# A change to a kernel

A Trainium2 kernel in Tile for eight cores. Each change is traced through the code before it is run; then its result is given, and at the end why.

## The inputs

From the reference program:

~~~python
kernel_name = 'mk_perceiver_d1_seqx_r4_1a2707'
~~~

The reference program's inputs, by name, type and shape, before any split over the cores:

~~~text
x: bfloat16 [4, 256, 256]
ctx_768: bfloat16 [4, 4096, 192]
L0_xattn_wq: bfloat16 [256, 256]
L0_xattn_bq: bfloat16 [256]
L0_xattn_wk: bfloat16 [256, 192]
L0_xattn_bk: bfloat16 [256]
L0_xattn_wv: bfloat16 [256, 192]
L0_xattn_bv: bfloat16 [256]
L0_xattn_wo: bfloat16 [256, 256]
L0_xattn_bo: bfloat16 [256]
L0_attn_w_qkv: bfloat16 [256, 768]
L0_attn_b_qkv: bfloat16 [768]
L0_attn_w_out: bfloat16 [256, 256]
L0_attn_b_out: bfloat16 [256]
L0_ffn_Wr: bfloat16 [256, 16]
L0_ffn_br: bfloat16 [16]
L0_ffn_W1: bfloat16 [16, 256, 1024]
L0_ffn_b1: bfloat16 [16, 1024]
L0_ffn_W2: bfloat16 [16, 1024, 256]
L0_ffn_b2: bfloat16 [16, 256]
~~~

## The kernel

This version passes the check below. Parts that the changes do not touch are left out, as marked.

~~~python
import numpy as np
import ml_dtypes
import concourse.bass as bass
import concourse.tile as tile
from concourse import mybir
BF = mybir.dt.bfloat16
F32 = mybir.dt.float32
AF = mybir.ActivationFunctionType
ALU = mybir.AluOpType
ALL = [list(range(8))]
EPS = 1e-5
SEL = 672
def input_shard_spec():
    b = ("core_a", "core_b")
    return {
        "x": (b, None, None),
        "ctx_768": (b, None, None),
        "L0_xattn_wq": ("hbm", None),
        "L0_xattn_bq": ("hbm",),
        "L0_xattn_wk": ("hbm", None),
        "L0_xattn_bk": ("hbm",),
# ... lines 22 to 37 stand in the diff
    for h in range(2):
        o = out[h]
        for s in range(160):
            half, d = (1 - h, s) if s < 32 else (h, s - 32)
            if s < 128:
                if d < 64:
                    o[half * 64 + d, s] = 1.0
                else:
                    o[half * 32 + d - 64, 128 + s] = 1.0
            else:
                o[half * 32 + d - 96, 256 + s - 128] = 1.0
            if half == 0:
                o[127 - d, 288 + s] = 1.0
            else:
                o[d, 448 + s] = 1.0
        r = np.arange(64)
        o[r, 608 + (63 - r if h == 0 else r)] = 1.0
    return np.concatenate([out[0], out[1]], axis=1)
def kernel(tc, ins, outs):
    nc = tc.nc
    out = outs[0]
    v, act, pe, pool = nc.vector, nc.scalar, nc.tensor, nc.gpsimd
    bf = ml_dtypes.bfloat16
    cst_d = nc.inline_tensor(_consts().astype(bf), name="cst_d")
    sel_d = nc.inline_tensor(_sels().astype(bf), name="sel_d")
    g = lambda n: ins[n]
    from contextlib import ExitStack
    with ExitStack() as st:
        W = st.enter_context(tc.sbuf_pool(name="wp", bufs=1))
        S = st.enter_context(tc.sbuf_pool(name="sp", bufs=1))
        early = tc.sbuf_pool(name="early", bufs=1)
        EP = early.__enter__()
        PS = st.enter_context(tc.psum_pool(name="ps", bufs=2))
        PA = st.enter_context(tc.psum_pool(name="pa", bufs=1))
        PM = st.enter_context(tc.psum_pool(name="pm", bufs=2))
        pid = nc.partition_id()
# ... lines 74 to 81 stand in the diff
        brow = W.tile([128, 128], BF, name="brow")
        b1n = W.tile([128, 128], BF, name="b1n")
        ctx_n = EP.tile([128, 32, 192], BF, name="ctx_n")
        ctx_v = g("ctx_768")[0].rearrange("(p k) d -> p k d", k=32)
        sel = W.tile([128, SEL], BF, name="sel")
        wo_n = W.tile([128, 2, 256], BF, name="wo_n")
        wqkv = W.tile([128, 2, 768], BF, name="wqkv")
        wout = W.tile([128, 2, 256], BF, name="wout")
        wr_b = W.tile([128, 2, 16], BF, name="wr_b")
        bo_b = W.tile([128, 256], BF, name="bo_b")
        bout_b = W.tile([64, 256], BF, name="bout_b")
        br_b = W.tile([64, 16], BF, name="br_b")
# ... lines 94 to 101 stand in the diff
        act.dma_start(out=cst[:], in_=cst_d[:, :])
        nc.sync.dma_start(out=wq_n[:], in_=g("L0_xattn_wq")[:, :])
        act.dma_start(out=brow[0:1, :], in_=g("L0_xattn_bq")[:].rearrange("(r p) -> r p", p=128))
        act.dma_start(out=brow[1:2, :], in_=g("L0_xattn_bk")[:].rearrange("(r p) -> r p", p=128))
        act.dma_start(out=brow[2:4, :], in_=g("L0_xattn_bv")[:].rearrange("(r p) -> r p", p=128))
        act.dma_start(out=brow[4:10, :], in_=g("L0_attn_b_qkv")[:].rearrange("(r p) -> r p", p=128))
        nc.sync.dma_start(out=wk_n[:], in_=g("L0_xattn_wk")[:, :])
        nc.sync.dma_start(out=wv_n[:], in_=g("L0_xattn_wv")[:, :])
        for c in range(8):
            nc.sync.dma_start(out=ctx_n[:, 4 * c:4 * c + 4, :], in_=ctx_v[:, 4 * c:4 * c + 4, :])
        nc.sync.dma_start(out=sel[:], in_=sel_d[:, bass.ds(par * SEL, SEL)])
        nc.sync.dma_start(out=wo_n[:], in_=g("L0_xattn_wo")[:, :].rearrange("(t p) d -> p t d", p=128))
        nc.sync.dma_start(out=wqkv[:], in_=g("L0_attn_w_qkv")[:, :].rearrange("(t p) d -> p t d", p=128))
        nc.sync.dma_start(out=wout[:], in_=g("L0_attn_w_out")[:, :].rearrange("(t p) d -> p t d", p=128))
        nc.sync.dma_start(out=wr_b[:], in_=g("L0_ffn_Wr")[:, :].rearrange("(t p) d -> p t d", p=128))
        nc.sync.dma_start(out=b1n[:], in_=g("L0_ffn_b1")[:, :].rearrange("e (m p) -> (e m) p", p=128))
        nc.sync.dma_start(out=b2n[0:16, :], in_=g("L0_ffn_b2")[:, :])
        nc.sync.dma_start(out=bo_b[:], in_=g("L0_xattn_bo")[:].unsqueeze(0).to_broadcast([128, 256]))
        nc.sync.dma_start(out=bout_b[:], in_=g("L0_attn_b_out")[:].unsqueeze(0).to_broadcast([64, 256]))
        nc.sync.dma_start(out=br_b[:], in_=g("L0_ffn_br")[:].unsqueeze(0).to_broadcast([64, 16]))
        W1s = [W1a[:, e] for e in range(12)]
        W2s = [W2a[:, e] for e in range(12)]
        def load_expert(e):
            nc.sync.dma_start(out=W1s[e], in_=g("L0_ffn_W1")[e].rearrange("(k p) h -> p k h", p=128))
            nc.sync.dma_start(out=W2s[e], in_=g("L0_ffn_W2")[e].rearrange("(m p) d -> p m d", p=128))
        for e in range(12):
            load_expert(e)
        ident = cst[:, 0:128]
# ... lines 130 to 135 stand in the diff
        pool.memset(V_t[:], 1.0)
        V2 = W.tile([128, 2, 16, 17], BF, name="V2")
        pool.memset(V2[:], 1.0)
        def rstd_of(var, n, w, name):
            r = S.tile([n, w, 1], F32, name=name)
            act.activation(out=r[:], in_=var, func=AF.Ln, bias=eps_t[0:n, :], scale=1.0)
            act.activation(out=r[:], in_=r[:], func=AF.Exp, scale=-0.5)
            return r
        def layernorm(src, n, dst, name):
            bs = S.tile([n, 6], F32, name=name + "_bs")
            mv = S.tile([n, 2], F32, name=name + "_mv")
            v.bn_stats(out=bs[:], in_=src)
            v.bn_aggr(out=mv[:], in_=bs[:])
            r = rstd_of(mv[:, 1:2].unsqueeze(1), n, 1, name + "_r")
            for d in (dst if isinstance(dst, (list, tuple)) else [dst]):
                v.tensor_scalar(out=d, in0=src, scalar1=mv[:, 0:1], scalar2=r[:, 0, :], op0=ALU.subtract, op1=ALU.mult)
        xh = EP.tile([128, 2, 256], BF, name="xh")
        bs1 = S.tile([128, 2, 6], F32, name="bs1")
        mv1 = S.tile([128, 2, 2], F32, name="mv1")
        for h in range(2):
            v.bn_stats(out=bs1[:, h, :], in_=x_t[:, h, :])
            v.bn_aggr(out=mv1[:, h, :], in_=bs1[:, h, :])
        r1 = rstd_of(mv1[:, :, 1:2], 128, 2, "r1")
        for h in range(2):
            v.tensor_scalar(out=xh[:, h, :], in0=x_t[:, h, :], scalar1=mv1[:, h, 0:1], scalar2=r1[:, h, :],
                            op0=ALU.subtract, op1=ALU.mult)
        bT_ps = misc([128, 128], BF)
        pe.transpose(out=bT_ps[:], in_=brow[:], identity=ident)
        bT = W.tile([128, 16], F32, name="bT")
        v.tensor_copy(out=bT[:], in_=bT_ps[:, 0:16])
        bTb = W.tile([128, 16], BF, name="bTb")
        v.tensor_copy(out=bTb[:], in_=bT_ps[:, 0:16])
        wq_ps = misc([128, 2, 128], BF)
        for k in range(2):
            pe.transpose(out=wq_ps[:, k, :], in_=wq_n[:, k * 128:(k + 1) * 128], identity=ident)
        wqT = EP.tile([128, 2, 128], BF, name="wqT")
        v.tensor_copy(out=wqT[:], in_=wq_ps[:])
        wkv_ps = misc([96, 4, 128], BF)
        for i, w in enumerate((wk_n, wv_n)):
            for k in range(2):
                pe.transpose(out=wkv_ps[:, 2 * i + k, :], in_=w[:, k * 96:(k + 1) * 96], identity=ident)
        wkvT = EP.tile([96, 4, 128], BF, name="wkvT")
        v.tensor_copy(out=wkvT[:], in_=wkv_ps[:])
        xT_ps = misc([128, 2, 256])
        first = True
        for k in range(2):
            for h in range(2):
                perm = flip if h == 0 else ident
                for base, d0, n in ((0, 0, 64), (128, 64, 32), (192, 96, 32)):
                    pe.matmul(xT_ps[:, k, base + h * n:base + h * n + n], lhsT=xh[:, h, k * 128:(k + 1) * 128],
                              rhs=perm[:, d0:d0 + n], start=True, stop=True)
        xT = EP.tile([128, 2, 256], BF, name="xT")
        v.tensor_copy(out=xT[:], in_=xT_ps[:])
        q_ps = misc([128, 256])
        for k in range(2):
            pe.matmul(q_ps[:], lhsT=wqT[:, k, :], rhs=xT[:, k, :], start=(k == 0), stop=(k == 1))
        QA = EP.tile([128, 4, 128], BF, name="QA")
        QB = EP.tile([128, 4, 64], BF, name="QB")
        QC = EP.tile([128, 8, 64], BF, name="QC")
        for Q, o, n, m, w in ((QA, 0, 128, bd4, 4), (QB, 128, 64, bd4, 4), (QC, 192, 64, bd, 8)):
            v.scalar_tensor_tensor(out=Q[:], in0=q_ps[:, o:o + n].unsqueeze(1).to_broadcast([128, w, n]),
                                   scalar=bT[:, 0:1], in1=m.unsqueeze(2).to_broadcast([128, w, n]),
                                   op0=ALU.add, op1=ALU.mult)
        KT = EP.tile([128, 4096], BF, name="KT")
        def proj(gi):
            t_ps = misc([96, 2, 4, 128], BF)
            for c in range(2):
                for kk in range(4):
                    pe.transpose(out=t_ps[:, c, kk, :], in_=ctx_n[:, gi * 4 + kk, c * 96:(c + 1) * 96], identity=ident)
            cT = EP.tile([96, 2, 512], BF, name="cT", bufs=2)
            v.tensor_copy(out=cT[:], in_=t_ps[:].rearrange("p c k n -> p c (k n)"))
            yield
            k_ps = misc([128, 512])
            for c in range(2):
                pe.matmul(k_ps[:], lhsT=wkvT[:, c, :], rhs=cT[:, c, :], start=(c == 0), stop=(c == 1))
            v.tensor_scalar(out=KT[:, gi * 512:(gi + 1) * 512], in0=k_ps[:], scalar1=bT[:, 1:2], scalar2=None, op0=ALU.add)
            yield
            v_ps = misc([128, 4, 128])
# ... lines 214 to 216 left out
                              start=(c == 0), stop=(c == 1))
            v.tensor_copy(out=V_t[:, gi * 4:gi * 4 + 4, :, 0:16].rearrange("p k i d -> p (k i) d"),
                          in_=v_ps[:].rearrange("p k (i d) -> p (k i) d", d=16))
            yield
        accs = [PA.tile([128, 512], F32, name="acc%d" % i) for i in range(2)]
        accA = [a[:, 0:136].rearrange("p (i d) -> p i d", d=17) for a in accs]
        accB = [a[:, 136:272].rearrange("p (j d) -> p j d", d=34) for a in accs]
        accC = accs[0][:, 272:408].rearrange("p (j d) -> p j d", d=34)
        started = [False, False]
        def av64(accX, cols, rhs, last):
            for kh in range(2):
                r = slice(64 * kh, 64 * kh + 64)
                pe.matmul(accX[kh], lhsT=cols[r], rhs=rhs[r], start=not started[kh], stop=last, skip_group_check=True)
                started[kh] = True
        def unit_A(kt):
            ps = PS.tile([128, 2, 512], F32, name="ps")
            for rr in range(2):
                r = slice(64 * rr, 64 * rr + 64)
                pe.matmul(ps[:, rr, :], lhsT=KT[r, kt * 128:(kt + 1) * 128],
                          rhs=QA[r].rearrange("p i q -> p (i q)"), start=True, stop=True)
            eS = EP.tile([128, 8, 128], BF, name="eS", bufs=4)
            act.activation(out=eS[:].rearrange("p i q -> p (i q)"), in_=ps[:].rearrange("p b n -> p (b n)"), func=AF.Exp)
            def av():
                for i in range(8):
                    av64([a[:, i, :] for a in accA], eS[:, i, :], V_t[:, kt, i, :], kt == 31)
            return av
        def unit_B(kt):
            ps = PS.tile([128, 2, 512], F32, name="ps")
            for b in range(2):
                for rr in range(2):
                    r = slice(64 * rr, 64 * rr + 64)
                    pe.matmul(ps[:, rr, 256 * b:256 * b + 256], lhsT=KT[r, (kt + b) * 128:(kt + b + 1) * 128],
                              rhs=QB[r].rearrange("p i q -> p (i q)"), start=True, stop=True)
            eS = EP.tile([128, 2, 2, 2, 128], BF, name="eS", bufs=4)
            act.activation(out=eS[:].rearrange("p r b j q -> p (r b j q)"), in_=ps[:].rearrange("p b n -> p (b n)"), func=AF.Exp)
            def av():
                for b in range(2):
                    for j in range(4):
                        av64([a[:, j, :] for a in accB], eS[:, j // 2, b, j % 2, :],
                             V_t[:, kt + b, 2 * j:2 * j + 2, :].rearrange("p i d -> p (i d)"), kt + b == 31)
            return av
        def unit_C(kt):
            ps = PS.tile([128, 2, 512], F32, name="ps")
            for b in range(2):
                pe.matmul(ps[:, b, :], lhsT=KT[:, (kt + b) * 128:(kt + b + 1) * 128],
                          rhs=QC[:].rearrange("p i q -> p (i q)"), start=True, stop=True)
            eS = EP.tile([128, 2, 4, 128], BF, name="eS", bufs=4)
            act.activation(out=eS[:].rearrange("p b j q -> p (b j q)"), in_=ps[:].rearrange("p b n -> p (b n)"), func=AF.Exp)
            def av():
                for b in range(2):
                    for j in range(4):
                        pe.matmul(accC[:, j, :], lhsT=eS[:, b, j, :],
# ... lines 269 to 280 stand in the diff
                p()
        def chain(*gens):
            for ge in gens:
                yield from ge
        for gi in range(2):
            for _ in proj(gi):
                pass
        def proj_rest():
            for gi in range(2, 8):
                for _ in proj(gi):
                    yield
                    yield
        def gather(mine, every):
            with tc.collective(replica_groups=ALL, shared_outs=[every], sems=1) as cc:
                (recv,) = cc.sems
                cc.remote_dma_broadcast_einops(every, mine, remote_sem=recv, repeat="R p f -> S p R f")
                cc.wait_inc(recv, 16, acquire=[every])
        def normalize(accX, n, dst):
            if n == 128:
                r = S.tile([128, 8, 1], F32, name="rA")
                v.reciprocal(out=r[:], in_=accX[:, :, 16:17])
                v.tensor_tensor(out=dst.rearrange("p (i d) -> p i d", d=16), in0=accX[:, :, 0:16],
                                in1=r[:].to_broadcast([128, 8, 16]), op=ALU.mult)
            else:
                r = S.tile([128, 4, 2], F32, name="rB")
                v.reciprocal(out=r[:], in_=accX.rearrange("p j (i d) -> p j i d", d=17)[:, :, :, 16])
                dd = dst.rearrange("p (j i d) -> p j i d", i=2, d=16)
                for i in range(2):
                    v.tensor_tensor(out=dd[:, :, i, :], in0=accX[64 * i:64 * i + 64, :, 17 * i:17 * i + 16],
                                    in1=r[64 * i:64 * i + 64, :, i:i + 1].to_broadcast([64, 4, 16]), op=ALU.mult)
        orderf = W.tile([64, 64], F32, name="orderf")
        woT = W.tile([128, 2, 256], BF, name="woT")
        b1T = W.tile([128, 16, 8], BF, name="b1T")
# ... lines 314 to 320 stand in the diff
            v.tensor_copy(out=wr_f[:], in_=wr_b[:])
            v.tensor_copy(out=identf[:], in_=ident)
            yield
            wo_ps = misc([128, 2, 256], BF)
            for t in range(2):
                for o in range(2):
                    pe.transpose(out=wo_ps[:, t, o * 128:(o + 1) * 128], in_=wo_n[:, o, t * 128:(t + 1) * 128], identity=ident)
            v.tensor_copy(out=woT[:], in_=wo_ps[:])
            b1T_ps = misc([128, 128], BF)
            pe.transpose(out=b1T_ps[:], in_=b1n[:], identity=ident)
            v.tensor_copy(out=b1T[:].rearrange("p e m -> p (e m)"), in_=b1T_ps[:])
            v.tensor_scalar(out=nb1[:].rearrange("p e m -> p (e m)"), in0=b1T_ps[:], scalar1=-1.0, scalar2=None, op0=ALU.mult)
            yield
# ... lines 334 to 340 stand in the diff
            v.tensor_tensor(out=ab[:], in0=ab_ps[:], in1=bout_b[:], op=ALU.add)
            yield
        units = []
        for kt in range(0, 32, 2):
            units += [lambda kt=kt: unit_A(kt), lambda kt=kt: unit_A(kt + 1), lambda kt=kt: unit_B(kt)]
        run(units, chain(proj_rest(), later_weights()))
        oE_m = W.tile([128, 256], BF, name="oE_m")
        oE_all = W.tile([128, 8, 256], BF, name="oE_all", tag="every", bufs=2)
        pool.memset(oE_m[:], 0.0)
        accS = S.tile([128, 272], F32, name="accS")
        v.tensor_copy(out=accS[:], in_=accs[1][:, 0:272])
        v.tensor_tensor(out=accS[:], in0=accs[0][:, 0:272], in1=accS[:], op=ALU.add)
        normalize(accS[:, 0:136].rearrange("p (i d) -> p i d", d=17), 128, oE_m[:, 0:128])
        normalize(accS[:, 136:272].rearrange("p (j d) -> p j d", d=34), 64, oE_m[0:64, 128:256])
        gather(oE_m[:], oE_all[:])
# ... lines 356 to 451 stand in the diff
            v.tensor_tensor(out=lg[:], in0=lp[:], in1=br_b[:], op=ALU.add)
            mx = S.tile([64, 8], F32, name="mx%d" % blk)
            v.max(out=mx[:], in_=lg[:])
            nm = S.tile([64, 1], F32, name="nm%d" % blk)
            v.tensor_scalar(out=nm[:], in0=mx[:, 0:1], scalar1=-1.0, scalar2=None, op0=ALU.mult)
# ... lines 457 to 569 stand in the diff
        gather(oC_m[:], oC_all[:])
        early.__exit__(None, None, None)
        LP = st.enter_context(tc.sbuf_pool(name="late", bufs=2, reuse_waits="tile"))
        W1b = LP.tile([128, 4, 2, 1024], BF, name="W1b", bufs=1)
        W2b = LP.tile([128, 4, 8, 256], BF, name="W2b", bufs=1)
        W1s += [W1b[:, e] for e in range(4)]
# ... lines 576 to 586 stand in the diff
~~~

## The check

Each version is built for the chip and then run in the instruction-level simulator with its race detector on. The run must end, and the outputs must be finite and agree with the reference within bounds. A version can fail by a data race, a semaphore race, a deadlock, NaN or inf, wrong values, a read of memory that it has not written, or a refusal by the build. The simulator fills memory that was never written with NaN and refuses most reads of bytes that still belong to an earlier tile. Tile gives a tile its slot at its first write; tiles of one tag take their slots in the order in which the code first writes them, while other ready work may be reordered; a deadlock over slots is found when the kernel is built.

## Change 1, to the kernel above

~~~diff
--- before.py
+++ after.py
@@ -22,16 +22,17 @@
         "L0_xattn_wv": ("hbm", None),
     }
 def _consts():
-    c = np.zeros((128, 396), np.float32)
+    c = np.zeros((128, 524), np.float32)
     p = np.arange(128)
     c[p, p] = 1.0
     c[p, 128 + 127 - p] = 1.0
     c[p, 256 + p // 16] = 0.25
     c[p, 392 + (p // 16) % 4] = 0.25
+    c[[0, 32], 396:524] = 1.0
     q = np.arange(64)
     key = np.arange(128)[:, None]
-    c[:, 264:328] = np.where(key < 32, q + key + 1, np.abs(q - (key - 32))) <= 32
-    c[:, 328:392] = np.abs(32 + q - key) <= 32
+    c[:, 264:328] = np.where(np.where(key < 32, q + key + 1, np.abs(q - (key - 32))) <= 32, 0.0, -30000.0)
+    c[:, 328:392] = np.where(np.abs(32 + q - key) <= 32, 0.0, -30000.0)
     return c
 def _sels():
     out = np.zeros((2, 128, SEL), np.float32)
@@ -74,8 +75,9 @@
         par = pid % 2
         def misc(shape, dt=F32):
             return PM.tile(shape, dt, name="misc", tag="misc")
+        act.preload_act_table_set("natural_log_exp_and_others")
         x_t = W.tile([128, 2, 256], BF, name="x_t")
-        cst = W.tile([128, 396], BF, name="cst")
+        cst = W.tile([128, 524], BF, name="cst")
         wq_n = EP.tile([128, 256], BF, name="wq_n")
         wk_n = EP.tile([128, 192], BF, name="wk_n")
         wv_n = EP.tile([128, 192], BF, name="wv_n")
@@ -94,8 +96,10 @@
         b2n = W.tile([128, 256], BF, name="b2n")
         W1a = W.tile([128, 12, 2, 1024], BF, name="W1a")
         W2a = W.tile([128, 12, 8, 256], BF, name="W2a")
+        xbp = W.tile([128, 256], BF, name="xbp")
         pool.memset(brow[:], 0.0)
         pool.memset(b2n[:], 0.0)
+        pool.memset(xbp[:], 0.0)
         eps_t = W.tile([128, 1], F32, name="eps_t")
         v.memset(eps_t[:], EPS)
         nc.sync.dma_start(out=x_t[:], in_=g("x")[0].rearrange("(h p) d -> p h d", p=128))
@@ -130,6 +134,7 @@
         flip = cst[:, 128:256]
         bd = cst[:, 256:264]
         bd4 = cst[:, 392:396]
+        on2 = cst[:, 396:524]
         maskE = cst[:, 264:328]
         maskL = cst[:, 328:392]
         V_t = EP.tile([128, 32, 8, 17], BF, name="V_t")
@@ -269,12 +274,15 @@
                                   rhs=V_t[:, kt + b, 2 * j:2 * j + 2, :].rearrange("p i d -> p (i d)"),
                                   start=(kt + b + j == 0), stop=(kt + b == 31), skip_group_check=True)
             return av
-        def run(units, side, lag=2, per=1):
+        def run(units, side, lag=2, wait=0):
             pend = []
             for u in units:
                 pend.append(u())
-                for _ in range(per):
-                    next(side, None)
+                if wait > 0:
+                    wait -= 1
+                else:
+                    w = next(side, None)
+                    wait = (w or 1) - 1
                 if len(pend) > lag:
                     pend.pop(0)()
             for p in pend:
@@ -314,7 +322,6 @@
         nb1 = W.tile([128, 16, 8], BF, name="nb1")
         wr_f = W.tile([128, 2, 16], F32, name="wr_f")
         identf = W.tile([128, 128], F32, name="identf")
-        xb = W.tile([128, 256], F32, name="xb")
         ab = W.tile([64, 256], F32, name="ab")
         def later_weights():
             v.tensor_copy(out=orderf[:], in_=sel[0:64, 608:672])
@@ -334,7 +341,11 @@
             xb_ps = misc([128, 256])
             for t in range(2):
                 pe.matmul(xb_ps[:], lhsT=bTb[:, 2 + t:3 + t].to_broadcast([128, 128]), rhs=woT[:, t, :], start=(t == 0), stop=(t == 1))
-            v.tensor_tensor(out=xb[:], in0=xb_ps[:], in1=bo_b[:], op=ALU.add)
+            xb = EP.tile([64, 256], F32, name="xb")
+            v.tensor_tensor(out=xb[:], in0=xb_ps[0:64, :], in1=bo_b[0:64, :], op=ALU.add)
+            v.tensor_copy(out=xbp[0:32, :], in_=xb[0:32, :])
+            v.tensor_copy(out=xbp[32:64, :], in_=xb[32:64, :])
+            v.tensor_tensor(out=xbp[32:64, :], in0=xb[32:64, :], in1=xbp[32:64, :], op=ALU.subtract)
             ab_ps = misc([64, 256])
             for t in range(2):
                 pe.matmul(ab_ps[:], lhsT=bTb[:, 8 + t:9 + t].to_broadcast([128, 64]), rhs=wout[:, t, :], start=(t == 0), stop=(t == 1))
@@ -356,96 +367,133 @@
         bat = (pid // 2) * 2
         oT = W.tile([128, 2, 160], BF, name="oT")
         x2T = W.tile([128, 2, 160], BF, name="x2T")
-        q2T = W.tile([128, 2, 160], F32, name="q2T")
         k2T = W.tile([128, 2, 160], BF, name="k2T")
-        def make_oT_E():
-            op = misc([128, 2, 128])
-            own = W.tile([128, 2, 256], BF, name="ownE")
-            v.tensor_copy(out=own[:], in_=oE_all[:, bass.ds(bat, 2), :])
-            for s in range(2):
-                pe.matmul(op[:, s, :], lhsT=own[:, s, 0:128], rhs=sel[:, 0:128], start=True, stop=False)
-                pe.matmul(op[:, s, :], lhsT=own[:, s, 128:256], rhs=sel[:, 128:256], start=False, stop=True)
-            v.tensor_copy(out=oT[:, :, 0:128], in_=op[:])
-        def make_oT_C():
-            op = misc([128, 2, 32])
-            own = W.tile([64, 2, 128], BF, name="ownC")
-            v.tensor_copy(out=own[:], in_=oC_all[:, bass.ds(bat, 2), :])
-            for s in range(2):
-                pe.matmul(op[:, s, :], lhsT=own[:, s, :], rhs=sel[0:64, 256:288], start=True, stop=True)
-            v.tensor_copy(out=oT[:, :, 128:160], in_=op[:])
-        def make_x1(c0, n, name):
-            p = misc([n, 256])
-            pe.matmul(p[:], lhsT=sel[:, 288 + c0:288 + c0 + n], rhs=x_t[:, 0, :], start=True, stop=False)
+        def bank(tag):
+            def f(shape, dt=F32):
+                if tag == "misc":
+                    return misc(shape, dt)
+                return (PS if tag == "ps" else PA).tile(shape, dt, name="t_" + tag, tag=tag)
+            return f
+        def x1_head(a, c0, n):
+            p = a([n, 256])
+            pe.matmul(p[:], lhsT=on2[:, 0:n], rhs=xbp[:], start=True, stop=False)
+            pe.matmul(p[:], lhsT=sel[:, 288 + c0:288 + c0 + n], rhs=x_t[:, 0, :], start=False, stop=False)
             pe.matmul(p[:], lhsT=sel[:, 448 + c0:448 + c0 + n], rhs=x_t[:, 1, :], start=False, stop=False)
+            return p
+        def x1_tail(p, c0, n):
             for s in range(2):
                 pe.matmul(p[:], lhsT=oT[:, s, c0:c0 + n], rhs=woT[:, s, :], start=False, stop=(s == 1))
-            x1 = W.tile([n, 256], F32, name=name)
-            v.tensor_tensor(out=x1[:], in0=p[:], in1=xb[0:n, :], op=ALU.add)
-            return x1
-        def transpose_x(src, n, dst):
-            tp = misc([128, 2, n], BF)
+        def transpose_x(a, src, n, dst):
+            tp = a([128, 2, n], BF)
             for k in range(2):
                 pe.transpose(out=tp[:, k, :], in_=src[:, k * 128:(k + 1) * 128], identity=ident[0:n, 0:n])
             v.tensor_copy(out=dst, in_=tp[:])
-        def qk(c0, n):
+        def block(blk, a1, a2, own, sources, c0, n, xc0, q0, k0, nk, mask, fast):
+            evac = act if fast else v
+            def add_bias(out, in_, b):
+                if fast:
+                    act.activation(out=out, in_=in_, func=AF.Identity, bias=b, scale=1.0)
+                else:
+                    v.tensor_scalar(out=out, in0=in_, scalar1=b, scalar2=None, op0=ALU.add)
+            def copy(out, in_):
+                if fast:
+                    act.copy(out=out, in_=in_)
+                else:
+                    v.tensor_copy(out=out, in_=in_)
+            p = x1_head(a2, c0, n)
+            yield 6
+            nw = 128 if blk == 0 else 32
+            op = a1([128, 2, nw])
+            for s in range(2):
+                for j, (lo, k, sc) in enumerate(sources):
+                    pe.matmul(op[:, s, :], lhsT=own[0:k, bass.ds(bat + s, 1), lo:lo + 128].rearrange("p o f -> p (o f)"),
+                              rhs=sel[0:k, sc:sc + nw], start=(j == 0), stop=(j == len(sources) - 1))
+            v.tensor_copy(out=oT[:, :, xc0:xc0 + nw], in_=op[:])
+            yield 1
+            x1_tail(p, c0, n)
+            xh2 = W.tile([n, 256], BF, name="xh2_%d" % blk)
+            layernorm(p[:], n, xh2[:], "ln2")
+            x1q = W.tile([64, 256], F32, name="x1q%d" % blk)
+            if blk == 0:
+                yield 3
+                transpose_x(a1, xh2, n, x2T[:, :, xc0:xc0 + n])
+                pq = x1_head(a2, q0, 64)
+                x1_tail(pq, q0, 64)
+                v.tensor_tensor(out=x1q[:], in0=pq[:], in1=ab[:], op=ALU.add)
+            else:
+                v.tensor_tensor(out=x1q[:], in0=p[:], in1=ab[:], op=ALU.add)
+                yield 4
+                transpose_x(a1, xh2, n, x2T[:, :, c0:c0 + n])
+            yield 1
+            qp = a2([128, 2, 2, n])
+            qo = q0 - c0
+            Q2 = W.tile([128, 2, 4, 64], BF, name="Q2_%d" % blk)
             for t in range(2):
-                p = misc([128, 2, n])
                 for w in range(2):
                     for k in range(2):
-                        pe.matmul(p[:, w, :], lhsT=wqkv[:, k, w * 256 + t * 128:w * 256 + t * 128 + 128],
+                        pe.matmul(qp[:, t, w, :], lhsT=wqkv[:, k, w * 256 + t * 128:w * 256 + t * 128 + 128],
                                   rhs=x2T[:, k, c0:c0 + n], start=(k == 0), stop=(k == 1))
-                v.tensor_scalar(out=q2T[:, t, c0:c0 + n], in0=p[:, 0, :], scalar1=bT[:, 4 + t:5 + t], scalar2=None, op0=ALU.add)
-                v.tensor_scalar(out=k2T[:, t, c0:c0 + n], in0=p[:, 1, :], scalar1=bT[:, 6 + t:7 + t], scalar2=None, op0=ALU.add)
-        def self_attn(blk, q0, k0, nk, mask, x1q):
-            vp = misc([nk, 256])
+                v.scalar_tensor_tensor(out=Q2[:, t], in0=qp[:, t, 0, qo:qo + 64].unsqueeze(1).to_broadcast([128, 4, 64]),
+                                       scalar=bT[:, 4 + t:5 + t], in1=bd4.unsqueeze(2).to_broadcast([128, 4, 64]),
+                                       op0=ALU.add, op1=ALU.mult)
+                add_bias(k2T[:, t, c0:c0 + n], qp[:, t, 1, :], bT[:, 6 + t:7 + t])
+            vp = a1([nk, 256])
             for k in range(2):
                 pe.matmul(vp[:], lhsT=x2T[:, k, k0:k0 + nk], rhs=wqkv[:, k, 512:768], start=(k == 0), stop=(k == 1))
-            v.tensor_copy(out=V2[0:nk, blk, :, 0:16], in_=vp[:].rearrange("p (i d) -> p i d", d=16))
-            Q2 = W.tile([128, 2, 8, 64], BF, name="Q2")
+            copy(V2[0:nk, blk, :, 0:16], vp[:].rearrange("p (i d) -> p i d", d=16))
+            ps = PS.tile([nk, 2, 512], F32, name="ps")
             for t in range(2):
-                v.tensor_tensor(out=Q2[:, t], in0=q2T[:, t, q0:q0 + 64].unsqueeze(1).to_broadcast([128, 8, 64]),
-                                in1=bd.unsqueeze(2).to_broadcast([128, 8, 64]), op=ALU.mult)
-            ps = PS.tile([nk, 2, 512], F32, name="ps")
-            e = S.tile([nk, 16, 64], BF, name="e2")
-            acc2 = misc([128, 8, 34])
+                for rr in range(2):
+                    pe.matmul(ps[:, rr, 256 * t:256 * t + 256], lhsT=ident[0:nk, 0:nk], rhs=mask[0:nk, :].unsqueeze(1).to_broadcast([nk, 4, 64]),
+                              start=(t == 0), stop=False, skip_group_check=True)
+            yield 1
+            e = S.tile([nk, 2, 2, 4, 64], BF, name="e2_%d" % blk)
             for t in range(2):
-                pe.matmul(ps[:, t, :], lhsT=k2T[:, t, k0:k0 + nk], rhs=Q2[:, t].rearrange("p i q -> p (i q)"), start=True, stop=True)
-                et = e[:, 8 * t:8 * t + 8, :]
-                act.activation(out=et.rearrange("p i q -> p (i q)"), in_=ps[:, t, :], func=AF.Exp)
-                v.tensor_tensor(out=et, in0=et, in1=mask[0:nk, :].unsqueeze(1).to_broadcast([nk, 8, 64]), op=ALU.mult)
-            for j in range(8):
-                pe.matmul(acc2[:, j, :], lhsT=e[:, 2 * j:2 * j + 2, :].rearrange("p i q -> p (i q)"),
-                          rhs=V2[0:nk, blk, 2 * j:2 * j + 2, :].rearrange("p i d -> p (i d)"), start=(j == 0), stop=True,
-                          skip_group_check=True)
-            r = S.tile([128, 8, 2], F32, name="r2")
-            v.reciprocal(out=r[:], in_=acc2[:].rearrange("p j (i d) -> p j i d", d=17)[:, :, :, 16])
-            o2 = S.tile([64, 8, 2, 16], BF, name="o2")
-            for i in range(2):
-                v.tensor_tensor(out=o2[:, :, i, :], in0=acc2[64 * i:64 * i + 64, :, 17 * i:17 * i + 16],
-                                in1=r[64 * i:64 * i + 64, :, i:i + 1].to_broadcast([64, 8, 16]), op=ALU.mult)
-            o2T = S.tile([128, 2, 64], BF, name="o2T")
-            transpose_x(o2[:].rearrange("p j i d -> p (j i d)"), 64, o2T[:])
-            p = misc([64, 256])
+                for rr in range(2):
+                    r = slice(64 * rr, 64 * rr + 64)
+                    pe.matmul(ps[:, rr, 256 * t:256 * t + 256], lhsT=k2T[r, t, k0:k0 + nk],
+                              rhs=Q2[r, t].rearrange("p i q -> p (i q)"), start=False, stop=True, skip_group_check=True)
+                act.activation(out=e[:, t].rearrange("p r i q -> p r (i q)"), in_=ps[:, :, 256 * t:256 * t + 256], func=AF.Exp)
+            yield 2
+            po = a2([64, 256])
+            pe.matmul(po[:], lhsT=identf[0:64, 0:64], rhs=x1q[:], start=True, stop=False)
+            acc2 = a1([128, 2, 4, 34])
+            o2 = S.tile([64, 2, 4, 2, 16], BF, name="o2_%d" % blk)
+            r2 = S.tile([128, 2, 4, 2], F32, name="r2_%d" % blk)
+            for t in range(2):
+                for j in range(4):
+                    pe.matmul(acc2[:, t, j, :], lhsT=e[:, t, j // 2, 2 * (j % 2):2 * (j % 2) + 2, :].rearrange("p i q -> p (i q)"),
+                              rhs=V2[0:nk, blk, 8 * t + 2 * j:8 * t + 2 * j + 2, :].rearrange("p i d -> p (i d)"),
+                              start=(t + j == 0), stop=True, skip_group_check=True)
+                v.reciprocal(out=r2[:, t], in_=acc2[:, t].rearrange("p j (i d) -> p j i d", d=17)[:, :, :, 16])
+                for i in range(2):
+                    v.tensor_tensor(out=o2[:, t, :, i, :], in0=acc2[64 * i:64 * i + 64, t, :, 17 * i:17 * i + 16],
+                                    in1=r2[64 * i:64 * i + 64, t, :, i:i + 1].to_broadcast([64, 4, 16]), op=ALU.mult)
+            yield 2
+            o2T = S.tile([128, 2, 64], BF, name="o2T_%d" % blk)
+            transpose_x(a1, o2[:].rearrange("p t j i d -> p (t j i d)"), 64, o2T[:])
+            yield 1
             for s in range(2):
-                pe.matmul(p[:], lhsT=o2T[:, s, :], rhs=wout[:, s, :], start=(s == 0), stop=(s == 1))
+                pe.matmul(po[:], lhsT=o2T[:, s, :], rhs=wout[:, s, :], start=False, stop=(s == 1))
+            xf = S.tile([64, 256], F32, name="x3f%d" % blk)
+            layernorm(po[:], 64, xf[:], "ln3")
             x2 = W.tile([64, 256], F32, name="x2_%d" % blk)
-            v.tensor_tensor(out=x2[:], in0=x1q, in1=ab[:], op=ALU.add)
-            v.tensor_tensor(out=x2[:], in0=p[:], in1=x2[:], op=ALU.add)
-            return x2
+            copy(x2[:], po[:])
+            yield 4 if blk == 0 else 99
+            yield from (moe_E if blk == 0 else moe_L)(a1, a2, x2, xf)
         C_T = W.tile([128, 2, 16], F32, name="C_T")
         C_n = W.tile([128, 256], BF, name="C_n")
-        def moe(blk, x2):
-            SU = S
-            xf = S.tile([64, 256], F32, name="x3f%d" % blk)
-            layernorm(x2[:], 64, xf[:], "ln3")
-            tp = misc([128, 2, 64])
+        def to_experts(blk, a1, a2, xf):
+            tp = a1([128, 2, 64])
             for k in range(2):
                 pe.transpose(out=tp[:, k, :], in_=xf[:, k * 128:(k + 1) * 128], identity=orderf[:])
+            x3T = S.tile([128, 2, 64], BF, name="x3T%d" % blk)
+            v.tensor_copy(out=x3T[:], in_=tp[:])
             x3f = S.tile([128, 2, 64], F32, name="x3Tf%d" % blk)
             v.tensor_copy(out=x3f[:], in_=tp[:])
-            x3T = S.tile([128, 2, 64], BF, name="x3T%d" % blk)
-            v.tensor_copy(out=x3T[:], in_=tp[:])
-            lp = misc([64, 16])
+            return x3T, x3f
+        def logits(blk, a, x3f):
+            lp = a([64, 16])
             for k in range(2):
                 pe.matmul(lp[:], lhsT=x3f[:, k, :], rhs=wr_f[:, k, :], start=(k == 0), stop=(k == 1))
             lg = S.tile([64, 16], F32, name="lg%d" % blk)
@@ -457,113 +505,136 @@
             ex = S.tile([64, 16], F32, name="ex%d" % blk)
             sm = S.tile([64, 1], F32, name="sm%d" % blk)
             act.activation(out=ex[:], in_=lg[:], func=AF.Exp, bias=nm[:], scale=1.0, accum_out=sm[:])
+            gb = S.tile([64, 128], BF, name="gb%d" % blk)
+            v.memset(gb[:], 0.0)
             rs = S.tile([64, 1], F32, name="rs%d" % blk)
             v.reciprocal(out=rs[:], in_=sm[:])
             gt = S.tile([64, 16], F32, name="gt%d" % blk)
             v.scalar_tensor_tensor(out=gt[:], in0=lg[:], scalar=mx[:, 1:2], in1=ex[:], op0=ALU.is_ge, op1=ALU.mult)
-            gb = S.tile([64, 128], BF, name="gb%d" % blk)
-            v.memset(gb[:], 0.0)
             v.tensor_scalar(out=gb[:, 0:16], in0=gt[:], scalar1=rs[:], scalar2=None, op0=ALU.mult)
-            gp = misc([128, 64], BF)
+            return gb
+        def gates_T(blk, a, gb):
+            gp = a([128, 64], BF)
             pe.transpose(out=gp[:], in_=gb[:], identity=ident[0:64, 0:64])
             gT = S.tile([128, 64], BF, name="gT%d" % blk)
             v.tensor_copy(out=gT[:], in_=gp[:])
+            return gT
+        def gates_all(blk, gT, evac):
+            G = S.tile([128, 16, 64], BF, name="G%d" % blk)
             gps = PS.tile([128, 16, 64], F32, name="gps", tag="ps")
-            for e in range(16):
-                pe.matmul(gps[:, e, :], lhsT=ident[:, e:e + 1].to_broadcast([128, 128]), rhs=gT[:], start=(e % 8 == 0), stop=True, skip_group_check=True)
-            G = S.tile([128, 16, 64], BF, name="G%d" % blk)
-            v.tensor_copy(out=G[:], in_=gps[:])
-            yield
-            ysum = S.tile([128, 2, 64], F32, name="ysum%d" % blk)
-            n = 65 if blk == 0 else 64
-            def w1(e):
-                hp = misc([128, 8, 64]) if blk == 0 else PS.tile([128, 8, 64], F32, name="hp", tag="ps")
-                for m in range(8):
-                    for k in range(2):
-                        pe.matmul(hp[:, m, :], lhsT=W1s[e][:, k, m * 128:(m + 1) * 128], rhs=x3T[:, k, :],
-                                  start=(k == 0), stop=(k == 1))
-                u = SU.tile([128, 8, 66], BF, name="u", tag="u%d" % blk, bufs=2)
-                v.tensor_tensor(out=u[:, :, 0:64], in0=hp[:], in1=nb1[:, e, :].unsqueeze(2).to_broadcast([128, 8, 64]), op=ALU.max)
-                if blk == 0:
-                    pool.tensor_copy(out=u[:, :, 64:65], in_=b1T[:, e, :].unsqueeze(2))
-                return u
-            def w2(e, u):
-                yp = PA.tile([128, 2, 66], F32, name="yp", tag="acc1")
-                for c in range(2):
-                    for m in range(8):
-                        pe.matmul(yp[:, c, 0:n], lhsT=W2s[e][:, m, c * 128:(c + 1) * 128], rhs=u[:, m, 0:n],
-                                  start=(m == 0), stop=(m == 7))
-                if blk == 0:
-                    v.tensor_copy(out=C_T[:, :, e:e + 1], in_=yp[:, :, 64:65])
-                Ge = G[:, e, :].unsqueeze(1).to_broadcast([128, 2, 64])
-                if e == 0:
-                    v.tensor_tensor(out=ysum[:], in0=yp[:, :, 0:64], in1=Ge, op=ALU.mult)
-                else:
-                    yg = S.tile([128, 2, 64], F32, name="yg%d" % blk, bufs=2)
-                    v.tensor_tensor(out=yg[:], in0=yp[:, :, 0:64], in1=Ge, op=ALU.mult)
-                    pool.tensor_tensor(out=ysum[:], in0=ysum[:], in1=yg[:], op=ALU.add)
-            prev = None
-            for e in range(17):
-                cur = w1(e) if e < 16 else None
-                yield
-                if prev is not None:
-                    w2(e - 1, prev)
-                    yield
-                prev = cur
-            if blk == 0:
-                cb = S.tile([128, 2, 128], BF, name="cb%d" % blk)
-                v.memset(cb[:], 0.0)
-                v.tensor_copy(out=cb[:, :, 0:16], in_=C_T[:])
-                cp = misc([128, 2, 128], BF)
-                for c in range(2):
-                    pe.transpose(out=cp[:, c, :], in_=cb[:, c, :], identity=ident)
-                v.tensor_tensor(out=C_n[:], in0=cp[:].rearrange("p c d -> p (c d)"), in1=b2n[:], op=ALU.add)
-            yo = misc([64, 256])
-            pe.matmul(yo[:], lhsT=gT[:], rhs=C_n[:], start=True, stop=False)
-            pe.matmul(yo[:], lhsT=orderf[:], rhs=x2[:], start=False, stop=True)
-            x2c = S.tile([64, 256], F32, name="x2c%d" % blk)
-            v.tensor_copy(out=x2c[:], in_=yo[:])
-            yt = misc([64, 256])
-            for c in range(2):
-                pe.transpose(out=yt[:, c * 128:(c + 1) * 128], in_=ysum[:, c, :], identity=identf[:])
-            res = W.tile([64, 256], BF, name="res%d" % blk)
-            v.tensor_tensor(out=res[:], in0=yt[:], in1=x2c[:], op=ALU.add)
+            for b in range(2):
+                for e in range(8 * b, 8 * b + 8):
+                    pe.matmul(gps[:, e, :], lhsT=ident[:, e:e + 1].to_broadcast([128, 128]), rhs=gT[:], start=True, stop=True)
+                evac(out=G[:, 8 * b:8 * b + 8, :], in_=gps[:, 8 * b:8 * b + 8, :])
+            return G
+        def w1(e, hp, u, x3T):
+            for m in range(8):
+                for k in range(2):
+                    pe.matmul(hp[:, m, :], lhsT=W1s[e][:, k, m * 128:(m + 1) * 128], rhs=x3T[:, k, :],
+                              start=(k == 0), stop=(k == 1))
+            v.tensor_tensor(out=u[:, :, 0:64], in0=hp[:], in1=nb1[:, e, :].unsqueeze(2).to_broadcast([128, 8, 64]), op=ALU.max)
+        def send(blk, res):
             every = W.tile([64, 8, 256], BF, name="every%d" % blk, tag="every", bufs=2)
             gather(res[:], every[:])
             ev = every[:].rearrange("p (b h) f -> p h b f", h=2)
             nc.sync.dma_start(out=out[:, 64 - 64 * blk:128 - 64 * blk, :].rearrange("b p f -> p b f"), in_=ev[:, 0])
-            nc.sync.dma_start(out=out[:, 128 + 64 * blk:192 + 64 * blk, :].rearrange("b p f -> p b f"), in_=ev[:, 1])
-        def chain_E():
-            make_oT_E()
-            yield
-            x1E = make_x1(0, 128, "x1E")
-            xh2 = W.tile([128, 256], BF, name="xh2E")
-            layernorm(x1E[:], 128, xh2[:], "ln2E")
-            yield
-            transpose_x(xh2, 128, x2T[:, :, 0:128])
-            x1Eq = make_x1(32, 64, "x1Eq")
-            yield
-            qk(0, 128)
-            yield
-            x2E = self_attn(0, 32, 0, 128, maskE, x1Eq[:])
-            yield
-            yield from moe(0, x2E)
-        def chain_L():
-            make_oT_C()
-            yield
-            x1L = make_x1(96, 64, "x1L")
-            xh2L = W.tile([64, 256], BF, name="xh2L")
-            layernorm(x1L[:], 64, xh2L[:], "ln2L")
-            yield
-            transpose_x(xh2L, 64, x2T[:, :, 96:160])
-            yield
-            qk(96, 64)
-            yield
-            x2L = self_attn(1, 96, 64, 96, maskL, x1L[:])
-            yield
-            yield from moe(1, x2L)
-        E = chain_E()
-        run([lambda kt=kt: unit_C(kt) for kt in range(0, 32, 2)], E)
+            act.dma_start(out=out[:, 128 + 64 * blk:192 + 64 * blk, :].rearrange("b p f -> p b f"), in_=ev[:, 1])
+        def moe_E(a1, a2, x2, xf):
+            x3T, x3f = to_experts(0, a1, a2, xf)
+            yield 1
+            gb = logits(0, a1, x3f)
+            ysum = S.tile([128, 2, 64], F32, name="ysum")
+            us = {}
+            for e in range(17):
+                if e < 16:
+                    u = S.tile([128, 8, 66], BF, name="u0", bufs=3)
+                    w1(e, misc([128, 8, 64]), u, x3T)
+                    v.tensor_copy(out=u[:, :, 64:65], in_=b1T[:, e, :].unsqueeze(2))
+                    us[e] = u
+                    yield 1
+                if e == 0:
+                    gT = gates_T(0, a1, gb)
+                    yield 1
+                if e == 1:
+                    G = gates_all(0, gT, v.tensor_copy)
+                    yield 1
+                if e == 0:
+                    continue
+                yp = PA.tile([128, 2, 66], F32, name="yp", tag="acc1")
+                for c in range(2):
+                    for m in range(8):
+                        pe.matmul(yp[:, c, 0:65], lhsT=W2s[e - 1][:, m, c * 128:(c + 1) * 128], rhs=us[e - 1][:, m, 0:65],
+                                  start=(m == 0), stop=(m == 7))
+                Ge = G[:, e - 1, :].unsqueeze(1).to_broadcast([128, 2, 64])
+                if e == 1:
+                    v.tensor_tensor(out=ysum[:], in0=yp[:, :, 0:64], in1=Ge, op=ALU.mult)
+                else:
+                    yg = S.tile([128, 2, 64], F32, name="yg", bufs=6)
+                    v.tensor_tensor(out=yg[:], in0=yp[:, :, 0:64], in1=Ge, op=ALU.mult)
+                    pool.tensor_tensor(out=ysum[:], in0=ysum[:], in1=yg[:], op=ALU.add)
+                v.tensor_copy(out=C_T[:, :, e - 1:e], in_=yp[:, :, 64:65])
+                yield 1
+            cb = S.tile([128, 2, 128], BF, name="cb")
+            v.memset(cb[:], 0.0)
+            v.tensor_copy(out=cb[:, :, 0:16], in_=C_T[:])
+            cp = a1([128, 2, 128], BF)
+            for c in range(2):
+                pe.transpose(out=cp[:, c, :], in_=cb[:, c, :], identity=ident)
+            v.tensor_tensor(out=C_n[:], in0=cp[:].rearrange("p c d -> p (c d)"), in1=b2n[:], op=ALU.add)
+            yield 1
+            yo = a2([64, 256])
+            pe.matmul(yo[:], lhsT=gT[:], rhs=C_n[:], start=True, stop=False)
+            pe.matmul(yo[:], lhsT=orderf[:], rhs=x2[:], start=False, stop=True)
+            x2c = S.tile([64, 256], F32, name="x2c")
+            v.tensor_copy(out=x2c[:], in_=yo[:])
+            yt = a2([64, 256])
+            for c in range(2):
+                pe.transpose(out=yt[:, c * 128:(c + 1) * 128], in_=ysum[:, c, :], identity=identf[:])
+            res = W.tile([64, 256], BF, name="res0")
+            v.tensor_tensor(out=res[:], in0=yt[:], in1=x2c[:], op=ALU.add)
+            send(0, res)
+        def moe_L(a1, a2, x2, xf):
+            x3T, x3f = to_experts(1, a1, a2, xf)
+            yield 1
+            us = {}
+            LAG = 4
+            for e in range(16 + LAG):
+                if e < 16:
+                    u = LP.tile([128, 8, 64], BF, name="u1", bufs=LAG + 2)
+                    w1(e, PS.tile([128, 8, 64], F32, name="hp", tag="ps"), u, x3T)
+                    us[e] = u
+                if e == 0:
+                    gb = logits(1, a1, x3f)
+                elif e == 1:
+                    gT = gates_T(1, a1, gb)
+                elif e == 2:
+                    G = gates_all(1, gT, act.copy)
+                    yT = PA.tile([128, 2, 64], F32, name="yT", tag="acc1")
+                    for c in range(2):
+                        pe.matmul(yT[:, c, :], lhsT=x2[:, c * 128:(c + 1) * 128], rhs=orderf[:], start=(c == 0), stop=False, skip_group_check=True)
+                if e >= LAG:
+                    f = e - LAG
+                    if f == 14:
+                        for c in range(2):
+                            pe.matmul(yT[:, c, :], lhsT=C_n[:, c * 128:(c + 1) * 128], rhs=gT[:], start=False, stop=False, skip_group_check=True)
+                    for c in range(2):
+                        for m in range(8):
+                            pe.matmul(yT[:, c, :], lhsT=W2s[f][:, m, c * 128:(c + 1) * 128], rhs=us[f][:, m, :],
+                                      start=False, stop=(f == 15 and m == 7), skip_group_check=True)
+                if LAG - 1 <= e < 16 + LAG - 1:
+                    f = e - LAG + 1
+                    v.tensor_tensor(out=us[f][:], in0=us[f][:], in1=G[:, f, :].unsqueeze(1).to_broadcast([128, 8, 64]), op=ALU.mult)
+                yield 1
+            yb = S.tile([128, 2, 64], BF, name="yb")
+            v.tensor_copy(out=yb[:], in_=yT[:])
+            rp = a1([64, 256], BF)
+            for c in range(2):
+                pe.transpose(out=rp[:, c * 128:(c + 1) * 128], in_=yb[:, c, :], identity=ident)
+            res = W.tile([64, 256], BF, name="res1")
+            v.tensor_copy(out=res[:], in_=rp[:])
+            send(1, res)
+        E = block(0, bank("misc"), bank("misc"), oE_all, ((0, 128, 0), (128, 64, 128)), 0, 128, 0, 32, 0, 128, maskE, False)
+        run([lambda kt=kt: unit_C(kt) for kt in range(0, 32, 2)], E, wait=1)
         oC_m = W.tile([64, 128], BF, name="oC_m")
         oC_all = W.tile([64, 8, 128], BF, name="oC_all")
         normalize(accC, 64, oC_m[:])
@@ -576,11 +647,10 @@
         W2s += [W2b[:, e] for e in range(4)]
         for e in range(12, 16):
             load_expert(e)
-        L = chain_L()
-        live = [L, E]
-        while live:
-            for ge in list(live):
-                try:
-                    next(ge)
-                except StopIteration:
-                    live.remove(ge)
+        L = block(1, bank("acc0"), bank("ps"), oC_all, ((0, 64, 256),), 96, 64, 128, 96, 64, 96, maskL, True)
+        wait = 0
+        for wait in L:
+            for _ in range(wait):
+                next(E, None)
+        for _ in E:
+            pass
~~~

### Trace

1. The hunks in order.
- `_consts`: 396 to 524 columns; rows 0 and 32 of 396:524 become ones; masks become 0 / -30000.
- Setup: an activation table preload; `cst` widened; `xbp` [128,256] BF with a memset; `on2`.
- `run`: yielded numbers now set the pace, through `wait`.
- `later_weights`: `xb` moves to EP and is split into `xbp`.
- The attention helpers become `block`, with `a1`/`a2` bank choices: misc (2 slots), `acc0` (1), `ps` (2 slots of two banks).
- `moe` becomes `moe_E`/`moe_L`; `yT` takes tag `acc1`, `u1` comes from LP.
- The tail drives E from L's yields.

2. Constants. `where(key < 32, ...) <= 32` is the inner condition, and the outer `np.where` gives 0 where it was 1 before. In bf16, -30000 is a large finite negative, and Exp of it is 0, so an additive mask before Exp equals a multiplied mask after it. `bd` and `bd4` keep columns 256:264 and 392:396.

3. Does `xbp` carry the bias? `xb_ps` has the same row on every partition. `xbp[0:32]` is bf16(xb), and `xbp[32:64]` becomes xb minus its bf16 value. `on2` selects rows 0 and 32, so the product is high part plus low part. Rows 64:128 come from `pool.memset(xbp[:], 0.0)`. The in-place subtract starts both inputs at partition 32, the same quadrant. No byte is unwritten.

4. Does the first `run` still finish its side work? Its generators yield None as far as printed, so `(w or 1) - 1` is 0 and each of the 48 units advances one step, as before. `proj_rest` takes 6·3·2 = 36, leaving 12 for `later_weights`, whose printed yields are few.

5. Second `run`, `wait=1`, 16 units. Unit 1 runs the head (yield 6), unit 7 `op`, unit 8 the tail and norm (yield 3), unit 11 transpose and `pq`, unit 12 `qp`, `vp` and the mask, unit 13 the scores (yield 2), unit 15 `po` and `acc2`. Could the two `ps` slots lock? E's `ps` is first written after unit 12's. Unit 13's tile needs a slot freed by unit 12's Exp, already emitted. E's own Exp follows at unit 13, so unit 14 is served.

6. Misc slots in block 0. `p` holds one; `op` takes the other and is released by the `oT` copy, on which `x1_tail` depends. `po` holds one while `acc2` and then the transpose share the other; `acc2` is released by the `o2` writes that precede the transpose. No cycle.

7. `own[0:k, bass.ds(bat + s, 1), lo:lo + 128]` goes straight to the stationary operand. For E, k=64 in the second source is enough: the selector's columns 128:256 use rows up to 63 and `oE_m` is zero beyond. For C, rows 0:64 and `sel[0:64, 256:288]` match the old code. The Trainium skill does not say how an offset held in a register reaches this operand; nothing printed speaks against it.

8. Mask accumulation. Each `ps[:, rr, :]` is 512 fp32, one 2 KiB bank. t=0 has `start=True` and clears that bank's bits; t=1 has start False and overwrites clear bits; the scores then add. The Trainium skill's PSUM page describes exactly this clear-per-bank and overwrite-or-add rule. Do different row tiles meet in one bank? rr=0 reads rows 0:64 into bank 0 and rr=1 rows 64:128 into bank 1, for both t. The full-row mask matmuls precede the scores. The Exp of t=0 against the scores of t=1 is a same-tile, same-bank pair that Tile orders. The mask's rhs is [nk,4,64] against an output of 256 columns: element counts agree.

9. Heads. `Q2[r, t]` with `bd4` gives head 8t+4rr+i. `acc2[:, t, j]` takes rr=j//2, i=2(j%2), head 8t+2j, and V2 takes 8t+2j. `acc2` is 272 fp32, one bank, with `start` only at t=j=0, so later columns overwrite cleared bits. Reading t=0 before t=1 writes is ordered by bank. Values agree.

10. `qp` is [128,2,2,128], 512 fp32. Each (t,w) group closes before the next start clears bits, so its data survives. For L, `x2T` columns 64:160 are E's 64:96 plus its own 96:160. E's readers of 96:128 were emitted before L writes there, a tracked WAR.

11. `po` opens with the fp32 identity times `x1q` and adds the projection: x1 + ab + attention, as formerly. `x1q` in block 1 is `p + ab`; in block 0 it is rebuilt for columns 32:96.

12. Tail. L yields 6, 1, 4, 1, 1, 2, 2, 1, 99. During the 6, L's open `p` holds one `ps` slot. E's `gates_all` takes the other and releases it after its two copies, before `qp`. On `acc0`, L writes `op`, `tp`, `vp`, `acc2` and so on in turn, each read before the next; `accC` was read by `normalize` first.

13. Do `yp` and the long-lived `yT` clash on the single `acc1` slot? E has at most about 45 steps left, so the 99 drains it, including `C_n` and `send(0, ...)`, before `moe_L` begins. Every `yp` precedes `yT`. `C_n` is written before L reads it at f=14.

14. `moe_L`, LAG 4. At e=2 `yT` gets x2 transposed and ordered, start only at c=0. At e=3 `us[0]` is multiplied by G; at e=4 it is used. e=18 scales `us[15]`, e=19 uses it and stops. At most five `u1` tiles are live with six slots. `hp` and `gps` rotate on `ps`; `yT` sits alone in its bank, so no other start clears its bits. The sum is W2(u·G) + C_n·gT + x2, the same formula.

15. `moe_E`: `u0` has three slots and two live; column 64 is written by VectorE before the 65-column read; column 65 is unread. Pool touches only SBUF in the `ysum` add.

16. Pools. The `early` exit comes after E's last EP-related work: `xb` is consumed in `later_weights`, and E and L use W, S and LP. Late use is 16384·2 + 6144 bytes, below the EP tiles it replaces. `every1` reuses `oE_all`'s slot, whose readers are now E's PE matmuls, before the C gather in program order. The collective ordering is unchanged. The extra `act.dma_start` in `send` waits for the E gather, which needs nothing from L's moe, so ACT does not close a cycle.

17. Weighing: no certain fault. The riskiest new access is the shared-bank mask and score accumulation, closed by `start=(t == 0)` and the rr-to-bank split; the slot clash on `acc1` is closed by the yield of 99. Residual doubt lies in builder acceptance of the dynamic stationary operand and the 3-D mask operand. The forecast is a pass.

Verdict before the run: it passes the check (chance of passing: 77 in 100).

### Result

The version passed the check.

## Why change 1 passed

A near version deadlocked:

~~~text
concourse.bass_interp.DeadlockException: Deadlock detected!
Tile yp_2540 (needed by I-2541, InstMatmult from kernel.py::564) is waiting for a slot of tag 'acc1' of pool 'pa' (bufs=1); all of that tag's slots are held by yT_2537.
Tile u0_2694 (needed by I-2712, InstTensorTensor from kernel.py::533) is waiting for a slot of tag 'u0' (without tag= or offset=, a tile's tag is its name) of pool 'sp' (bufs=3); all of that tag's slots are held by u0_2376, u0_2478, u0_2581.
[cut]
~~~

From that version to this one:

~~~diff
--- before.py
+++ after.py
@@ -443,6 +443,8 @@
             copy(V2[0:nk, blk, :, 0:16], vp[:].rearrange("p (i d) -> p i d", d=16))
             ps = PS.tile([nk, 2, 512], F32, name="ps")
-            for b in range(2):
-                pe.matmul(ps[:, b, :], lhsT=ident[0:nk, 0:nk], rhs=mask[0:nk, :].unsqueeze(1).to_broadcast([nk, 8, 64]), start=True, stop=False)
+            for t in range(2):
+                for rr in range(2):
+                    pe.matmul(ps[:, rr, 256 * t:256 * t + 256], lhsT=ident[0:nk, 0:nk], rhs=mask[0:nk, :].unsqueeze(1).to_broadcast([nk, 4, 64]),
+                              start=(t == 0), stop=False, skip_group_check=True)
             yield 1
             e = S.tile([nk, 2, 2, 4, 64], BF, name="e2_%d" % blk)
@@ -478,5 +480,5 @@
             x2 = W.tile([64, 256], F32, name="x2_%d" % blk)
             copy(x2[:], po[:])
-            yield 4
+            yield 4 if blk == 0 else 99
             yield from (moe_E if blk == 0 else moe_L)(a1, a2, x2, xf)
         C_T = W.tile([128, 2, 16], F32, name="C_T")
~~~

The likeliest break was tag `acc1` of pool `PA`, which has one slot and now serves E's `yp` and L's long-lived `yT`. `yT` is opened at `e == 2` of `moe_L` and is not finished until f = 15. At f = 14 it needs `C_n`. `C_n` is built in `moe_E` from `C_T`, whose columns come from `yp` tiles. So `yT` must not take the slot before E's last `yp`.

`yield 4 if blk == 0 else 99` ensures that. After the second `run`, E needs 39 more resumptions. L's earlier yields 6, 1, 4, 1, 1, 2, 2, 1 give 18, so 21 remain, and 99 drains E before `moe_L` is entered.

With `yield 4` E stood at 22. Three more yields of `moe_L` brought it to 25; `yT` was then written, and resumption 26 wrote a `yp`. The message shows that pair: `yp_2540` waiting for `acc1`, held by `yT_2537`. The wait on `u0_2694` follows, since the three held `u0` tiles include ones whose readers are `yp` matmuls that cannot run.

The deciding rule, that a slot is kept until its tile's last accessor, is shown by the code and the message. The mask lines that also differ do not touch `acc1`.

The trace in hindsight. The forecast was right. Step 13 decided it: the 99 drains E, so every `yp` and `C_n` precede `yT`. Its "at most about 45 steps left" is a loose bound; the recount gives 39 after the second `run` and 21 when 99 is yielded. No conclusion of a step is false here. Step 12 reads as if `gates_all` ran during the 6; it is the seventh resumption after the second `run`, in the yield of 1 that follows, while `p` is still open, so its argument about the `ps` slots holds. Step 17 ranked the mask accumulation above this slot; the near run shows that `acc1` is where a small edit does deadlock. Step 4's "few" can be counted: `later_weights` is printed in full, partly in the diff, and has three yields, so its work ends by unit 39 of 48. The pass settles the doubts of steps 7 and 17 about the stationary operand with a register offset and the 3-D mask operand for the build and simulator; on a chip they are not run.

To carry over. When two interleaved generators share a one-slot tag and one keeps its tile open while awaiting a result of the other, count the resumptions to check that the other's last tile of that tag is written first.
